# A change to a kernel

A Trainium2 kernel in raw Bass. Each change is traced through the code before it is run; then its result is given, and at the end why.

## The inputs

From the reference program:

~~~python
kernel_name = 'mk_decoder_postln_d1_seqx_r4_98a34b'
~~~

The reference program's inputs, by name, type and shape:

~~~text
x: float32 [4, 512, 256]
ctx_1024: float32 [4, 512, 256]
L0_attn_w_in: float32 [128, 256]
L0_attn_w_out: float32 [256, 128]
L0_attn_w_gate: float32 [256, 256]
L0_attn_b_gate: float32 [256]
L0_attn_log_decay: float32 [64]
L0_attn_frequency: float32 [64]
L0_attn_coupling: float32 [4, 16, 16]
L0_attn_w_mlp1: float32 [1024, 256]
L0_attn_b_mlp1: float32 [1024]
L0_attn_w_mlp2: float32 [256, 1024]
L0_attn_b_mlp2: float32 [256]
L0_attn_ln1_g: float32 [256]
L0_attn_ln1_b: float32 [256]
L0_attn_ln2_g: float32 [256]
L0_attn_ln2_b: float32 [256]
L0_xattn_wq_w: float32 [256, 256]
L0_xattn_wq_b: float32 [256]
L0_xattn_wk_w: float32 [256, 256]
L0_xattn_wk_b: float32 [256]
L0_xattn_wv_w: float32 [256, 256]
L0_xattn_wv_b: float32 [256]
L0_xattn_wo_w: float32 [256, 256]
L0_xattn_wo_b: float32 [256]
L0_ffn_Wr: float32 [48, 256]
L0_ffn_W1: float32 [48, 4, 256, 256]
L0_ffn_b1: float32 [48, 4, 256]
L0_ffn_W2: float32 [48, 4, 256, 64]
L0_ffn_b2: float32 [48, 4, 64]
~~~

## The kernel

This version passes the check below. Parts that the changes do not touch are left out, as marked.

~~~python
from contextlib import ExitStack
import numpy as np
import concourse.bass as bass
from concourse import mybir
F32 = mybir.dt.float32
BF16 = mybir.dt.bfloat16
U32 = mybir.dt.uint32
I32 = mybir.dt.int32
ALU = mybir.AluOpType
ACT = mybir.ActivationFunctionType
AX = mybir.AxisListType
P = 128
B, T, D = 4, 512, 256
TT = T // P
KT = D // P
NK = 64
C = 64
NCH = T // C
CH, CK = 4, 16
MLP = 1024
MT = MLP // P
NH, HD = 16, 16
GH = 4
NG = NH // GH
NPC = 3
# ... lines 26 to 31 stand in the diff
VW = 32
E, S = 48, 4
M2 = 256
KO = D // S
CAP = int(1.5 * B * T / E)
NP = E // 2
RING = 6
APART = 18
KEPT = 2
SUMS_IN = [(0, 1), (2, 7), (3, 4), (5, 6)]
W1C = 2 * KT * S * M2
W2C = 2 * S * (M2 // P) * KO
ARENA = 21120
EPS = 1e-5
# ... lines 46 to 49 left out
LAST_IN_BANK = [max(n + 1 for n in range(NG * NSH) if n % 3 == u) for u in range(3)]
# ... lines 51 to 53 left out
MID = 2
def _cut(tiles, cuts):
    banks = [(i, n, heads) for i in tiles
             for n, heads in enumerate(SHARED_Q[i], sum(len(q) for q in SHARED_Q[:i]))]
    return banks[:cuts[0]], banks[cuts[0]:cuts[1]], banks[cuts[1]:]
SCORED = [_cut(tiles, cuts) for tiles, cuts in zip(TILES_OF, CUTS)]
TASKS = {
    (0, 0): ([("query_in", 0, 1), ("query_in", 1, 1)], [], [], []),
    (0, 2): ([], [("bias", 0, 0)], [], []),
    (0, 3): ([], [("query", 0, 1)], [("query", 1, 1)], [("heads", 1, -1)]),
    (1, 0): ([("key", 0, 1)], [], [], []),
    (1, 1): ([("output", 0, -1)], [("split_q", 0, 1)], [("key", 1, 1)], []),
    (1, 3): ([], [], [("output", 1, -1), ("split_k", 0, 1)], [("stats", 0, -1)]),
    (2, 0): ([("value", 0, 1)], [], [], []),
# ... lines 68 to 74 stand in the diff
HIDDEN = (4, 5, 0, 1)
TWO_PI_HI = 6.28125
TWO_PI_LO = 2 * np.pi - 6.28125
ROUND = 12582912.0
V_G1, V_B1, V_G2, V_B2, V_BM, V_DEC, V_FRQ, V_K, V_Q = 0, 2, 4, 6, 8, 16, 17, 18, 20
VCOLS = 22
R_GATE, R_M2, R_V, R_O = (256 * n for n in range(4))
RCOLS = 4 * 256
class Signal:
    def __init__(self, sem, per, unit=1):
        self.s, self.per, self.unit = sem, per, unit
    def now(self, b, k):
        return (b * self.per + (self.per + k)) * self.unit
    def before(self, b, k):
        return (b * self.per + k) * self.unit
def build(nc, x, ctx_in, w_in, w_gate, w_out, coupling, w_mlp1, w_mlp2, w_q, w_kv, w_o, w_r,
          vecs, rows, b1, b2, experts, out):
    x2_rows = nc.dram_tensor("x2_rows", (B * T, D), F32, kind="Internal").ap()
    sums = nc.dram_tensor("sums", (4 * B * T, D), F32, kind="Internal").ap()
    b2_rows = nc.dram_tensor("b2_rows", (NP, NPC, 2, D), BF16, kind="Internal").ap()
    pieces = nc.dram_tensor("pieces", (2, NPC, KT, P, T), BF16, kind="Internal").ap()
    stack = ExitStack()
    with stack:
        def sb(name, shape, dt=F32):
            return stack.enter_context(nc.sbuf_tensor(name, shape, dt))
        def sem(name):
            return stack.enter_context(nc.semaphore(name))
        def signal(name, per, unit=1):
            return Signal(sem(name), per, unit)
        PS = stack.enter_context(nc.psum_tensor("PS", [P, 8 * 512], F32))
        def bank(n, k=1):
            return PS[:, n * 512:(n + k) * 512]
        X = sb("X", [P, B * TT, D])
        Y = sb("Y", [P, B * TT, D])
        A = sb("arena", [P, ARENA])
        ring_a = sb("ring_a", [P, 3, W1C + W2C])
        ident = sb("ident", [P, P])
        identb = sb("identb", [P, P], BF16)
        cos_t = sb("cos_t", [P, C])
        sin_t = sb("sin_t", [P, C])
        sin_u = sb("sin_u", [P, C])
        vec = sb("vec", [P, VCOLS])
        row = sb("row", [P, 6 * D])
        wq_s = sb("wq_s", [P, KT, D])
        wkv_s = sb("wkv_s", [P, KT, 2 * D])
        wo_s = sb("wo_s", [P, KT, D])
        wr_s = sb("wr_s", [P, KT, 64])
        stats = sb("stats", [P, TT, 6])
        mv = sb("mv", [P, TT, 2])
        ve = sb("ve", [P, TT])
        rstd = sb("rstd", [P, TT])
        mhalf = sb("mhalf", [P, TT])
# ... lines 127 to 133 stand in the diff
        used = [0]
        def carve(n):
            a = used[0]
            used[0] += n
            assert used[0] <= ARENA, used
            return A[:, a:a + n]
        wm1_s = carve(KT * MLP).rearrange("p (k n) -> p k n", k=KT)
        wm2_s = carve(MT * D).rearrange("p (k n) -> p k n", k=MT)
        xT2 = carve(KT * T).rearrange("p (k n) -> p k n", k=KT)
        xn = carve(TT * D).rearrange("p (t n) -> p t n", t=TT)
        wi_s = carve(KT * P).rearrange("p (k n) -> p k n", k=KT)
        wg_s = carve(KT * D).rearrange("p (k n) -> p k n", k=KT)
        wc_s = carve(D)
        wout_s = carve(D)
# ... lines 148 to 166 left out
        QTs = carve(NH * T // 2).bitcast(BF16).rearrange("p (h n) -> p h n", h=NH)
        pbs = carve(2 * GH * T)
        pb = [pbs[:, n * GH * T:(n + 1) * GH * T].rearrange("p (h n) -> p h n", h=GH)
# ... lines 170 to 175 left out
        kp = carve(NPC * KT * T // 2).bitcast(BF16).rearrange("p (c k n) -> p c k n", c=NPC, k=KT)
# ... lines 177 to 179 left out
        qp = over[:, 0:NPC * KT * T // 2].bitcast(BF16)\
            .rearrange("p (c k n) -> p c k n", c=NPC, k=KT)
        qr = over[:, NPC * KT * T // 2:NPC * KT * T // 2 + KT * T]\
# ... lines 183 to 189 left out
        assert NPC * KT * T // 2 + KT * T <= W1C
# ... lines 191 to 221 left out
        pair_of = yr[0:2 * NPC, 2432:2496].bitcast(BF16)
# ... lines 223 to 225 left out
        b2_s = [x_flat[0:2 * NPC, 2048 + n * D:2048 + n * D + D // 2].bitcast(BF16)
                for n in range(RING)]
        b2_f = over[0:E, W1C:W1C + D]
        b2_p = over[0:E, W1C + D:W1C + D + NPC * D // 2].bitcast(BF16)\
            .rearrange("p (c n) -> p c n", c=NPC)
        flat = [m[:, :, :].rearrange("p k n -> p (k n)") for m in (wkv_s, wq_s, wo_s)] + [row]
        free = [(m, a) for m in flat for a in range(0, m.shape[1], D)]
        def reuse():
            m, a = free.pop(0)
# ... lines 235 to 283 left out
        kpr = signal("kpr", KT)
        qpr = signal("qpr", KT)
        ksa = signal("ksa", KT + 1)
        ksd = signal("ksd", KT + 1)
        qsa = signal("qsa", KT + 1)
        qsd = signal("qsd", KT + 1)
        k_out = signal("k_out", 1, 16)
        q_out = signal("q_out", 1, 16)
        kq_in = [signal(f"kq_in{g}", NRD, 16) for g in range(NG)]
        ones = sem("ones")
        owns = sem("owns")
        vpr = signal("vpr", 2)
        vev = signal("vev", 2)
        smm = signal("smm", NG * NSH)
# ... lines 298 to 304 stand in the diff
        pvs = signal("pvs", NG * TT)
        oev = signal("oev", NG)
        otp = signal("otp", NG)
        odv = signal("odv", NG * 2)
        o2t = signal("o2t", KT)
        o2e = signal("o2e", KT)
        omm = signal("omm", 2)
        ln4 = signal("ln4", 2 + 3 * TT)
        rs4 = signal("rs4", 2)
        x2t = signal("x2t", KT)
        x2e = signal("x2e", KT)
        lgm = signal("lgm", 1)
        lge = signal("lge", 1)
        x2o = signal("x2o", 2, 16)
# ... lines 319 to 347 left out
        three = sem("three")
        fjoin = sem("fjoin")
        flast = sem("flast")
        fnorm = sem("fnorm")
        fstat = sem("fstat")
        fvar = sem("fvar")
        froot = sem("froot")
        fout = sem("fout")
        stored = sem("stored")
        vset = sem("vset")
        pool_held = sem("pool_held")
        dve_held = sem("dve_held")
        offs = sem("offs")
        b2_in = sem("b2_in")
# ... lines 362 to 368 stand in the diff
            return bank(b - 1, 2).rearrange("p (t d) -> p t d", d=D)
        def logit_rows(b):
            return slice(64, P) if isinstance(b, int) and b >= 2 else slice(0, 64)
        def chain(p):
            return (p % 2, p // 2) if p < APART else (0, p - APART // 2)
        x_v = x.rearrange("b (t p) d -> b p t d", p=P)
        ctx_v = ctx_in.rearrange("b (k p) t -> b p k t", p=P)
        pieces_v = [pieces[n].rearrange("c k p t -> p c k t") for n in range(2)]
        out_v = out.rearrange("b (t p) d -> p (b t) d", p=P)
        x2_v = x2_rows.rearrange("(p b t) d -> b p t d", p=P, b=B)
        sums_v = sums.rearrange("(a p b t) d -> a b p t d", p=P, b=B, a=4)
        sums_all = sums.rearrange("(a p n) d -> a p n d", p=P, a=4)
        def wide(ap, n):
            return ap.unsqueeze(1).to_broadcast([ap.shape[0], n, ap.shape[1]])
        spare_banks = [5, 7]
        score_banks, exp_banks = (0, 1, 2), (3, 4)
        def spare(k):
            return bank(spare_banks[k % 2])
        def slots(b, do, first=False, last=False):
            for g in range(NG):
                prev = (b, g - 1) if g > 0 else None if first else (b - 1, NG - 1)
                then = (b, g + 1) if g + 1 < NG else None if last else (b + 1, 0)
# ... lines 391 to 398 left out
        late = [(name, 0, k) for *_, name, k, ahead in IN_TIME if name == "value" and ahead > 0]
        finish = [(name, B - 1, k) for *_, name, k, ahead in IN_TIME if ahead < 0]
        halves = (slice(0, NK), slice(NK, P)), (slice(NK, P), slice(0, NK))
        block = stack.enter_context(nc.Block())
        @block.sync
        def _(sp):
# ... lines 405 to 415 left out
            sp.dma_start(row[:, R_M2:RCOLS], rows[:, R_M2:].to_broadcast([P, RCOLS - R_M2]))\
# ... lines 417 to 435 left out
            sp.wait_ge(consts, CONSTS)
            for a in range(1, 4):
                sp.dma_start(sums_all[a], wide(zrow[:], B * TT)).then_inc(zsum, 16)
# ... lines 439 to 453 left out
            def key_out(b):
                sp.wait_ge(ksd.s, ksd.now(b, KT + 1))
                sp.dma_start(pieces_v[0], kp).then_inc(k_out.s, 16)
            def query_out(b):
                sp.wait_ge(qsd.s, qsd.now(b, KT + 1))
                sp.dma_start(pieces_v[1], qp).then_inc(q_out.s, 16)
            def pieces_in(b, g, n, dst, runs, landed):
                heads = slice(GH * g, GH * g + GH)
                at = GH * (g % 2)
                if g == 0:
                    sp.wait_ge(landed.s, landed.now(b, 1))
                for r, c in enumerate(runs):
                    part = pieces[n, c, g // 2].rearrange("(d h) t -> d h t", d=HD)[:, at:at + GH, :]\
                        .rearrange("d h t -> d (h t)")
                    sp.dma_start(dst[HD * r:HD * r + HD, heads, :].rearrange("p h t -> p (h t)"),
# ... lines 469 to 472 left out
            def queries_in(b, g):
                sp.wait_ge(stm.s, stm.before(b, (g + 1) * NSH))
                pieces_in(b, g, 1, QTs, Q_PIECES, q_out)
            def outputs(b):
                sp.wait_ge(ln4.s, ln4.now(b, 2 + 3 * TT))
# ... lines 478 to 483 left out
            sp.wait_ge(b2_split, 2 * NPC - 1)
            for c in range(NPC):
# ... lines 486 to 489 left out
            sp.wait_ge(b2_out, 16 * NPC)
# ... lines 491 to 546 left out
            for b in range(B):
                tiles = slice(b * TT, (b + 1) * TT)
# ... lines 549 to 565 left out
        @block.gpsimd
        def _(pool):
            for g in (rs1, res, rs2, rs3):
                pool.sem_inc(g.s, g.per)
            pool.sem_inc(yrot.s, yrot.per + 1)
            step = [0]
            def const(ins):
                step[0] += 1
                ins.then_inc(consts, 1)
            def settle():
                pool.wait_ge(consts, step[0])
            const(pool.memset(ident[:], 0.0))
            const(pool.memset(identb[:], 0.0))
            const(pool.memset(causal[:], 0.0))
# ... lines 580 to 585 stand in the diff
                const(pool.affine_select(out=m[:], in_=m[:], compare_op=ALU.not_equal, fill=1.0,
                                         base=0, pattern=[[-1, P]], channel_multiplier=1))
            const(pool.affine_select(out=causal[:], in_=causal[:],
                                     compare_op=ALU.is_ge, fill=NEG, base=0,
                                     pattern=[[-1, P]], channel_multiplier=1))
            settle()
            const(pool.memset(decay.rearrange("p (n c) -> p n c", c=C)[:, :, C - 1:C], 0.0))
            def root(norm, rs, b, k):
                pool.wait_ge(norm.s, norm.now(b, k))
                pool.sem_inc(pool_held, 1)
                pool.tensor_scalar(ve[:], mv[:, :, 1], EPS, None, ALU.add).then_inc(rs.s, 1)
                pool.wait_ge(rs.s, rs.now(b, 1))
                pool.tensor_tensor(rstd[:], ve[:], mhalf[:], ALU.pow).then_inc(rs.s, 1)
            def rotated(b):
# ... lines 600 to 602 left out
                pool.tensor_tensor(yc.rearrange("p (n c) -> p n c", c=C), y3,
                                   wide(cos_t[:], NCH), ALU.mult).then_inc(yrot.s, 1)
            def ahead(b):
# ... lines 606 to 612 left out
                pool.tensor_tensor(xb, xb, wide(row[:, R_M2:R_M2 + D], TT), ALU.add)\
# ... lines 614 to 630 left out
            for c in range(NPC):
                pool.tensor_copy(b2_p[:, c, :], b2_f).then_inc(b2_split, 1)
                pool.wait_ge(b2_split, 2 * c + 1)
                if c + 1 < NPC:
                    pool.tensor_tensor(b2_f, b2_f, b2_p[:, c, :], ALU.subtract)\
# ... lines 636 to 644 left out
            for g in range(NG):
                if g == 2:
                    pool.wait_ge(m2.s, m2.now(B - 1, 1))
                pool.tensor_copy(KTs[SK:SX, GH * g:GH * g + GH, :],
                                 own[SK:SX, :].unsqueeze(2).to_broadcast([SX - SK, GH, T]))\
                    .then_inc(ones, 1)
            pool.wait_ge(ones, NG)
# ... lines 652 to 655 left out
            def with_bias(b):
# ... lines 657 to 659 left out
                pool.tensor_tensor(xb, xb, wide(row[:, R_O:R_O + D], TT), ALU.add)\
                    .then_inc(xob.s, 1)
            def pool_slot(b, g, j, prev, then, *steps):
                pool.wait_ge(exq.s, exq.now(b, g * NSH + FIRST[j] + len(SHARED[j])))
                pool.sem_inc(pool_held, 1)
                pool.affine_select(out=pb[j % 2][:, :, 0:P], in_=pb[j % 2][:, :, 0:P],
                                   compare_op=ALU.is_ge, fill=0.0, base=0,
                                   pattern=[[0, GH], [1, P]], channel_multiplier=-1)\
                    .then_inc(msk.s, 1)
                for name, c, k in steps[0] + steps[1] + steps[2] + steps[3]:
                    if name == "bias":
                        with_bias(c)
                    elif name == "stats":
                        root(ln4, rs4, c, 2 + 2 * TT)
# ... lines 674 to 677 left out
            root(ln4, rs4, B - 1, 2 + 2 * TT)
# ... lines 679 to 684 left out
            for c in range(NPC):
# ... lines 686 to 689 left out
            lo = slice(0, 64)
# ... lines 691 to 732 left out
            for b in range(2):
                tiles = slice(b * TT, (b + 1) * TT)
# ... lines 735 to 739 left out
            for b in range(B - 1):
                tiles = slice(b * TT, (b + 1) * TT)
# ... lines 742 to 748 left out
                pool.tensor_tensor(fshift[:, tiles], fmv[:, tiles, 0], frstd[:, tiles], ALU.mult)\
                    .then_inc(froot, 1)
                pool.wait_ge(froot, 4 * b + 3)
                pool.tensor_scalar(fshift[:, tiles], fshift[:, tiles], -1.0, None, ALU.mult)\
                    .then_inc(froot, 1)
            last = slice((B - 1) * TT, B * TT)
# ... lines 755 to 758 left out
            pool.tensor_tensor(fshift[:, last], fshift[:, last], frstd[:, last], ALU.mult)\
                .then_inc(froot, 1)
        @block.vector
        def _(dve):
# ... lines 763 to 778 left out
            def norm(sig, rs, src, dst, first, b, before=None):
                tile = lambda t: src[:, first + t, :]
                dve.wait_ge(rs.s, rs.now(b, 2))
                if before is not None:
                    dve.wait_ge(*before)
                for t in range(TT):
                    dve.tensor_scalar(dst(t), tile(t),
                                      mv[:, t, 0:1], rstd[:, t:t + 1],
                                      ALU.subtract, ALU.mult).then_inc(sig.s, 1)
# ... lines 788 to 797 left out
            dve.wait_ge(consts, CONSTS)
            dve.wait_ge(w_vec, 16)
            link(dve.tensor_copy(ph, ph_i))
            link(dve.tensor_scalar(ph, ph, vec[:, V_FRQ:V_FRQ + 1], None, ALU.mult))
            turns, angle = rot2[:, 0:2 * C], rot2[:, 2 * C:4 * C]
            sine, cosine = slice(0, C), slice(C, 2 * C)
            for at, turn in (sine, 0.0), (cosine, 0.25):
                link(dve.tensor_scalar(turns[:, at], ph, float(1 / (2 * np.pi)), turn, ALU.mult,
                                       ALU.add))
            link(dve.tensor_scalar(turns, turns, ROUND, ROUND, ALU.add, ALU.subtract))
            norm(ln1, rs1, X, lambda t: xn1[:, t, :], 0, 0, (xt1.s, xt1.before(0, 1)))
            by_turn = lambda m: m.rearrange("p (n c) -> p n c", c=C)
            link(dve.scalar_tensor_tensor(by_turn(angle), by_turn(turns), -TWO_PI_HI, wide(ph, 2),
                                          ALU.mult, ALU.add))
            link(dve.scalar_tensor_tensor(angle, turns, -TWO_PI_LO, angle, ALU.mult, ALU.add))
# ... lines 813 to 815 left out
            assert step[0] == ANGLES, step
            dve.wait_ge(trig, 1)
            link(dve.tensor_scalar(decay, decay, mag, None, ALU.mult))
            assert step[0] == SETUP, step
            def rotate(b):
                ps0 = bank(2).rearrange("p (n c) -> p n c", c=C)
                dve.wait_ge(beta.s, beta.now(b, 1))
                dve.tensor_tensor(rot.rearrange("p (n c) -> p n c", c=C), ps0,
                                  wide(cos_t[:], NCH), ALU.mult).then_inc(rots.s, 1)
                for to, at in halves:
                    dve.tensor_tensor(rot2.rearrange("p (n c) -> p n c", c=C)[to], ps0[at],
                                      wide(sin_u[at, :], NCH), ALU.mult).then_inc(rots.s, 1)
# ... lines 828 to 831 left out
                dve.tensor_tensor_scan(ysc[:, ::-1], decay[:, ::-1], rot[:, ::-1], 0.0,
                                       ALU.mult, ALU.add).then_inc(rots.s, 1)
# ... lines 834 to 837 left out
            def crossed(b):
                dve.wait_ge(rots.s, rots.now(b, 6))
                y3, ys3 = (m.rearrange("p (n c) -> p n c", c=C) for m in (ysc, ys))
                for to, at in halves:
                    dve.tensor_tensor(ys3[to], y3[at], wide(sin_t[at, :], NCH), ALU.mult)\
                        .then_inc(yrot.s, 1)
            def both_parts(b):
                dve.wait_ge(rots.s, rots.now(b, 6))
                y3, yc3, ys3 = (m.rearrange("p (n c) -> p n c", c=C) for m in (ysc, yc, ys))
                dve.tensor_tensor(yc3, y3, wide(cos_t[:], NCH), ALU.mult).then_inc(yrot.s, 1)
                dve.wait_ge(trig, 7)
                for to, at in halves:
                    dve.tensor_tensor(ys3[to], y3[at], wide(sin_t[at, :], NCH), ALU.mult)\
# ... lines 851 to 854 left out
            def gate_in(b):
# ... lines 856 to 858 left out
                dve.tensor_tensor(gz, bank(6, 2).rearrange("p (t n) -> p t n", t=TT),
                                  wide(row[:, R_GATE:R_GATE + D], TT), ALU.add)\
                    .then_inc(gpre.s, 1)
            def gate_out(b):
                dve.wait_ge(gact.s, gact.now(b, 1))
                dve.wait_ge(hmm.s, hmm.now(b, 1))
                dve.tensor_tensor(hg, bank(2, 2).rearrange("p (t n) -> p t n", t=TT), gz,
                                  ALU.mult).then_inc(hgs.s, 1)
# ... lines 867 to 893 left out
                ln_mid(b)
            ln_in_statistics(1)
            dve.wait_ge(trig, 5)
            rotate(0)
            both_parts(0)
            gate_in(0)
            ln_in_norm(1)
            gate_out(0)
            residual(0)
            ln_mid(0)
            with dve.Fori(0, B - 2) as b:
                recurrence(b + 1)
                ln_out(b)
                ln_out_norm(b)
# ... lines 908 to 914 stand in the diff
                              .rearrange("p (h c) -> p h c", h=GH), AX.X, ALU.add)\
                .then_inc(owns, 1)
            dve.wait_ge(res.s, res.now(B - 1, 1))
            def rest(read, done, parts, left, bias):
                def step(b, m):
                    dve.wait_ge(read.s, read.now(b, m + 1))
                    dve.wait_ge(done.s, done.before(b, KT + 1))
                    dve.scalar_tensor_tensor(left[:, m, :], spare(m), vec[:, bias + m:bias + m + 1],
                                             parts[:, 0, m, :], ALU.add, ALU.subtract)\
                        .then_inc(done.s, 1)
                return step
            def last_piece(read, done, parts, left):
                def step(b, k):
                    dve.wait_ge(read.s, read.now(b, KT + 1))
                    dve.wait_ge(done.s, done.now(b, KT))
                    dve.tensor_tensor(parts[:, 2], left, parts[:, 1], ALU.subtract)\
                        .then_inc(done.s, 1)
                return step
            def dve_value(b, m):
# ... lines 934 to 937 left out
                for t in range(TT):
                    ins = dve.tensor_tensor(Vb[:, t, 8 * m:8 * m + 8, 0:HD],
                                            spare(m)[:, t * P:(t + 1) * P]
                                            .rearrange("p (h d) -> p h d", d=HD), bias, ALU.add)
                ins.then_inc(vev.s, 1)
            def maxima(group, banks):
                for i, u, heads in banks:
                    b, g = group
                    w = (i + 1) * P
                    if u == 0:
                        dve.wait_ge(mneg.s, mneg.now(b, 4 * (g - 1)) if g >= 2
                                    else mneg.before(b, 4 * (NG + g - 1)))
                    dve.wait_ge(smm.s, smm.now(b, g * NSH + u + 1))
                    dve.tensor_reduce(Mx[:, g % 2, i, heads[0]:heads[-1] + 1],
# ... lines 952 to 970 stand in the diff
                if g == 0:
                    dve.wait_ge(o2t.s, o2t.before(b, KT))
                dve.reciprocal(rden[:], o[:, :, :, HD]).then_inc(odv.s, 1)
                dve.wait_ge(odv.s, odv.now(b, 2 * g + 1))
                dve.tensor_tensor(
                    otok[:, :, g * GH * HD:(g + 1) * GH * HD]
                    .rearrange("p t (h v) -> p t h v", h=GH), o[:, :, :, 0:HD],
                    rden[:].unsqueeze(3).to_broadcast([P, TT, GH, HD]), ALU.mult)\
                    .then_inc(odv.s, 1)
            def dve_output(b, m):
                dve.wait_ge(omm.s, omm.now(b, m + 1))
                dve.wait_ge(xob.s, xob.now(b, 1))
                dve.wait_ge(x2o.s, x2o.before(b, 2))
                dve.wait_ge(x2t.s, x2t.before(b, KT))
                dve.tensor_tensor(x2b[:, 2 * m:2 * m + 2, :],
                                  spare(m).rearrange("p (t n) -> p t n", t=2),
                                  X[:, bass.ds(b * TT + 2 * m, 2), :], ALU.add).then_inc(ln4.s, 1)
            def dve_stats(b, k):
                dve.wait_ge(ln4.s, ln4.now(b, 2))
                statistics(ln4, x2b, 0, b, 2)
            def dve_norm(b, k):
                norm(ln4, rs4, x2b, lambda t: x2b[:, t, :], 0, b)
            dve_steps = {"key": rest(ksa, ksd, kp, kr, V_K), "query": rest(qsa, qsd, qp, qr, V_Q),
                         "value": dve_value, "split_k": last_piece(ksa, ksd, kp, kr),
                         "split_q": last_piece(qsa, qsd, qp, qr), "output": dve_output,
                         "stats": dve_stats, "norm": dve_norm}
            def dve_do(steps):
                for name, c, k in steps:
                    if name in dve_steps:
                        dve_steps[name](c, k)
            def dve_slot(b, g, j, prev, then, *steps):
                shares = SCORED[j] if then is not None else ([], [], [])
                of = len(SHARED[j])
                half = len(shares[0]) * min(MID, of) // of
                maxima(then, shares[0][:half])
                dve_do(steps[0])
                maxima(then, shares[0][half:])
                if j == 0 and prev is not None:
# ... lines 1009 to 1014 stand in the diff
                    negate(*then)
                dve_do(steps[3])
            spare_banks[:] = 2, 3
            dve_do(early + middle + late)
            ln_out(B - 1)
            spare_banks[:] = 5, 7
            for share in SCORED:
# ... lines 1022 to 1027 stand in the diff
                slots(b, dve_slot)
            slots(B - 1, dve_slot, last=True)
            divide(B - 1, NG - 1)
            for m in range(2):
                dve.wait_ge(omm.s, omm.now(B - 1, m + 1))
                if m == 0:
                    dve.wait_ge(xob.s, xob.now(B - 1, 1))
                    dve.wait_ge(x2o.s, x2o.before(B - 1, 2))
                    dve.wait_ge(x2t.s, x2t.before(B - 1, KT))
                pair = slice(2 * m, 2 * m + 2)
                dve.tensor_tensor(x2b[:, pair, :], bank(m).rearrange("p (t n) -> p t n", t=2),
                                  X[:, (B - 1) * TT + 2 * m:(B - 1) * TT + 2 * m + 2, :], ALU.add)\
                    .then_inc(ln4.s, 1)
                dve.wait_ge(ln4.s, ln4.now(B - 1, 3 * m + 1))
                for t in range(2 * m, 2 * m + 2):
                    dve.bn_stats(stats[:, t, :], x2b[:, t, :]).then_inc(ln4.s, 1)
            dve.wait_ge(ln4.s, ln4.now(B - 1, 2 + TT))
            for t in range(TT):
                dve.bn_aggr(mv[:, t, :], stats[:, t, :]).then_inc(ln4.s, 1)
            dve_norm(B - 1, 0)
            dve.wait_ge(x2t.s, x2t.now(B - 1, KT))
            dve.tensor_copy(x2T[:, 1, :], spare(1)).then_inc(x2e.s, 1)
# ... lines 1050 to 1063 left out
            lo = slice(0, 64)
            tile_of = far_v
            then(dve.tensor_scalar(tile_of, top_i, float(1 / P), 0.5 / P - 0.5, ALU.mult, ALU.add))
            then(dve.tensor_scalar(tile_of, tile_of, ROUND, ROUND, ALU.add, ALU.subtract))
            then(dve.scalar_tensor_tensor(top_f, tile_of, 1.0 / (B * TT) - P, top_i, ALU.mult,
                                          ALU.add))
            then(dve.tensor_scalar(far_i[lo, :], top_f[64:P, ::-1], 0.5, None, ALU.add))
            then(dve.tensor_tensor(sel_i[lo, :], top_f[lo, :], far_i[lo, :], ALU.subtract))
            dve.wait_ge(far_in, 1)
            then(dve.tensor_tensor(pick[lo, :], top_v[lo, :], near_v[lo, :], ALU.is_ge))
            then(dve.tensor_tensor(sel_i[lo, :], sel_i[lo, :], pick[lo, :], ALU.mult))
# ... lines 1075 to 1077 left out
            then(dve.tensor_scalar(smx[lo, 1:2], top_v[lo, 0:1], near_v[lo, CAP - 1:CAP], -1.0,
                                   ALU.max, ALU.mult))
# ... lines 1080 to 1082 left out
            then(dve.tensor_scalar(icol, rows_at, float(B * TT), None, ALU.mult))
            assert steps[0] == ROWS, steps
            dve.wait_ge(offs, 4)
            then(dve.tensor_scalar(jcf, rows_at, float(B * TT), off, ALU.mult, ALU.add))
# ... lines 1087 to 1091 left out
            then(dve.tensor_scalar(sel_v[lo, :], sel_v[lo, :], smx[lo, 3:4], None, ALU.mult))
# ... lines 1093 to 1101 left out
            def hidden_bias(p):
                for a in range(2):
# ... lines 1104 to 1106 left out
                    dve.tensor_tensor(
# ... lines 1108 to 1110 left out
                        .rearrange("p e c a -> p (e c a)").unsqueeze(2).to_broadcast([P, 8, CAP]),
                        ALU.add).then_inc(hbs.s, 1)
            def weigh(p, u, free):
                dve.wait_ge(y2m.s, y2m.now(p, 1))
                if free is not None:
                    dve.wait_ge(*free)
                dve.tensor_scalar(ye[u % RING], bank(5 + u % 2)[:, 0:D], wcol[:, bass.ds(p, 1)],
                                  None, ALU.mult).then_inc(yws.s, 1)
            def choose(p):
# ... lines 1120 to 1122 left out
                for h, first in enumerate((off, far_off)):
                    half = slice(h * B * TT // 2, (h + 1) * B * TT // 2)
# ... lines 1125 to 1154 left out
            def four(b):
                tiles = slice(b * TT, (b + 1) * TT)
# ... lines 1157 to 1182 left out
            last = slice((B - 1) * TT, B * TT)
            dve.wait_ge(fvar, B * TT)
            dve.tensor_scalar(fve[:, last], fmv[:, last, 1], EPS, None, ALU.add).then_inc(flast, 1)
            dve.tensor_scalar(fshift[:, last], fmv[:, last, 0], -1.0, None, ALU.mult)\
                .then_inc(flast, 1)
            dve.wait_ge(froot, 4 * (B - 1) + 1)
            for t in range(B * TT - 2, B * TT):
                dve.tensor_scalar(X[:, t, :], final_sum(B - 1, t % TT), fmv[:, t, 0:1],
                                  frstd[:, t:t + 1], ALU.subtract, ALU.mult).then_inc(fnorm, 1)
        @block.scalar
        def _(act):
# ... lines 1194 to 1198 left out
            act.dma_start(row[:, R_GATE:R_GATE + D],
                          rows[:, R_GATE:R_GATE + D].to_broadcast([P, D])).then_inc(w_gate_s, 16)
# ... lines 1201 to 1225 left out
            act.wait_ge(setup, ANGLES)
            act.activation(cos_t[:], ys[:, C:2 * C], ACT.Sin).then_inc(trig, 1)
            upper, lower = slice(0, NK), slice(NK, P)
# ... lines 1229 to 1233 left out
            act.activation(wc_s, bank(0)[:, 0:D], ACT.Copy).then_inc(wc_mm, 1)
# ... lines 1235 to 1247 left out
            for g in (xte, ksa, qsa, nte, exq, oev, o2e, x2e, lge):
                act.sem_inc(g.s, g.per)
            act.wait_ge(res.s, res.now(B - 1, 1))
            def plain(written, read, dst):
                def step(b, k):
                    act.wait_ge(written.s, written.now(b, k + 1))
                    act.activation(dst[:, k, :], spare(k), ACT.Copy).then_inc(read.s, 1)
                return step
            def first_piece(made, read, sent, parts, bias):
                def step(b, m):
                    act.wait_ge(made.s, made.now(b, m + 1))
                    act.wait_ge(sent.s, sent.before(b, 1))
                    act.activation(parts[:, 0, m, :], spare(m), ACT.Identity,
                                   bias=vec[:, bias + m:bias + m + 1]).then_inc(read.s, 1)
                return step
            def middle_piece(done, read, parts, left):
                def step(b, k):
                    act.wait_ge(done.s, done.now(b, KT))
                    act.activation(parts[:, 1], left, ACT.Copy).then_inc(read.s, 1)
                return step
            def act_logits(b, k):
                act.wait_ge(lgm.s, lgm.now(b, 1))
                at = b % 2 if isinstance(b, int) else b
                act.activation(LG2[logit_rows(b), bass.ts(at, T)], spare(0)[logit_rows(b), :],
# ... lines 1272 to 1281 stand in the diff
                for n, heads in enumerate(SHARED[j], FIRST[j]):
                    if n == FIRST[j]:
                        act.wait_ge(pvs.s, pvs.now(b, t - 1) if t >= 2
                                    else pvs.before(b, NG * TT + t - 1))
                    act.wait_ge(stm.s, stm.now(b, g * NSH + n + 1))
                    act.activation(
                        pb[j % 2][:, heads[0]:heads[-1] + 1, 0:w],
                        bank(exp_banks[(g * NSH + n) % 2])[:, 0:len(heads) * w]
                        .rearrange("p (h n) -> p h n", h=len(heads)),
                        ACT.Exp, scale=float(HD) ** -0.5).then_inc(exq.s, 1)
                    yield n - FIRST[j] + 1
            def group_out(b, g):
                act.wait_ge(otp.s, otp.now(b, g) if g > 0 else otp.before(b, NG))
                act.wait_ge(pvs.s, pvs.now(b, TT * (g + 1)))
                act.activation(oTs, bank(6), ACT.Copy).then_inc(oev.s, 1)
            act_steps = {"query_in": plain(xtp, xte, aT),
                         "key": first_piece(kpr, ksa, k_out, kp, V_K),
                         "query": first_piece(qpr, qsa, q_out, qp, V_Q),
                         "split_k": middle_piece(ksd, ksa, kp, kr),
                         "split_q": middle_piece(qsd, qsa, qp, qr),
                         "heads": plain(o2t, o2e, oT2), "turn": plain(x2t, x2e, x2T),
# ... lines 1303 to 1307 left out
            def act_slot(b, g, j, prev, then, *steps):
                if j == 0 and prev is not None:
# ... lines 1310 to 1314 left out
                if j == TT - 1 and then is not None:
# ... lines 1316 to 1330 left out
            group_out(B - 1, NG - 1)
            act_do([("heads", B - 1, 1), ("turn", B - 1, 0), ("logits", B - 1, 0)])
# ... lines 1333 to 1337 left out
            def tokens(p):
                act.wait_ge(xgt.s, xgt.now(p, 1))
                act.wait_ge(h1m.s, h1m.before(p, 2))
                act.activation(xgT.rearrange("p k n -> p (k n)"), bank(0)[:, 0:KT * P], ACT.Copy)\
                    .then_inc(xge.s, 1)
            def first_half(p):
                act.wait_ge(h1m.s, h1m.now(p, 1))
                act.wait_ge(htm.s, htm.before(p, 1))
                act.activation(HB[:, 0:512], bank(1), ACT.Copy).then_inc(hea.s, 1)
# ... lines 1347 to 1384 left out
        def _(pe):
            for g in (xt1, beta, hmm, xt2, m1, m2):
                pe.sem_inc(g.s, g.per)
            def run_idle(n, at):
                for _ in range(n):
                    pe.matmul(bank(at), identb[:], wide(ident[:].bitcast(BF16), 2), start=True,
# ... lines 1391 to 1403 left out
            def project(b, free=None):
# ... lines 1405 to 1410 left out
                if free is not None:
# ... lines 1412 to 1450 left out
            pe.wait_ge(consts, CONSTS)
# ... lines 1452 to 1468 left out
                expand(b, range(MT))
                mix(b + 1)
                pe.wait_ge(gpre.s, gpre.now(b + 1, 1))
                shrink(b, range(TT))
                turn_1(b + 2)
                turn_2(b + 1)
                project(b + 2, ln3.now(b, 1))
            expand(B - 2, range(MT))
            mix(B - 1)
            pe.wait_ge(gpre.s, gpre.now(B - 1, 1))
            shrink(B - 2, range(TT))
            turn_2(B - 1)
            for g in (xtp, kpr, qpr, vpr, smm, ntp, stm, pvs, otp, o2t, omm, x2t, lgm):
# ... lines 1482 to 1490 stand in the diff
                for t in range(TT):
                    mm = pe.transpose(o[:, t * P:(t + 1) * P], src[:, t, k * P:(k + 1) * P],
                                      ident[:])
                return mm
            def pe_query_in(b, k):
                if k == 0:
                    pe.wait_ge(xs_in.s, xs_in.now(b, 1))
                turned(take(k, xte, xte.now(b, k + 1)), xs, k).then_inc(xtp.s, 1)
            def projected(o, xt, w, m):
                for t in range(2):
                    for k in range(KT):
                        mm = pe.matmul(o[:, t * D:(t + 1) * D],
                                       xt[:, k, (2 * m + t) * P:(2 * m + t + 1) * P], w[:, k, :],
# ... lines 1504 to 1509 left out
            def pe_key(b, m):
                pe.wait_ge(c_in[b % 2].s, c_in[b % 2].now(b // 2, 1))
                pe_features(take(m, ksd, ksd.now(b, m + 1)), wkv_s[:, :, m * P:(m + 1) * P], cTs[b % 2])\
                    .then_inc(kpr.s, 1)
            def pe_query(b, m):
                pe.wait_ge(xte.s, xte.now(b, KT))
                pe_features(take(m, qsd, qsd.now(b, m + 1)), wq_s[:, :, m * P:(m + 1) * P], aT)\
                    .then_inc(qpr.s, 1)
            def pe_value(b, m):
                pe.wait_ge(c_in[b % 2].s, c_in[b % 2].now(b // 2, 1))
                o = take(m, vev, vev.now(b, m + 1))
# ... lines 1521 to 1526 left out
            def scores(group, banks):
                for i, u, heads in banks:
# ... lines 1529 to 1531 left out
                        pe.wait_ge(kq_in[g].s, kq_in[g].now(b, NRD))
                    if u >= 3 or g > 0:
                        pe.wait_ge(mxs.s, mxs.now(b, NSH * g + u - 2))
                    else:
                        pe.wait_ge(mxs.s, mxs.before(b, LAST_IN_BANK[u]))
                    o = bank(score_banks[(g * NSH + u) % 3])
                    pe.matmul(o[:, 0:len(heads) * w].rearrange("p (h n) -> p h n", h=len(heads))
                              [:, :, i * P:w], identb[:], wide(causal[:], len(heads)),
                              start=True, stop=False, skip_group_check=True)
                    for a, h in enumerate(heads):
                        mm = pe.matmul(o[:, a * w:(a + 1) * w],
                                       QTs[0:SK, g * GH + h, i * P:(i + 1) * P],
                                       KTs[0:SK, g * GH + h, 0:w], start=False, stop=True,
                                       skip_group_check=True)
# ... lines 1546 to 1561 stand in the diff
                        pe.wait_ge(exq.s, exq.before(b, NG * NSH + n - 1))
                    for a, h in enumerate(heads):
                        mm = pe.matmul(bank(exp_banks[(g * NSH + n) % 2])[:, a * w:(a + 1) * w],
                                       KTs[0:SX, g * GH + h, j * P:(j + 1) * P],
                                       QTs[0:SX, g * GH + h, j * P:T], start=True, stop=True)
                    mm.then_inc(stm.s, 1)
                    yield
            def values(b, g, j):
                pe.wait_ge(msk.s, msk.now(b, g * TT + j + 1))
                if j == 0:
                    pe.wait_ge(oev.s, oev.now(b, g) if g > 0 else oev.before(b, NG))
                    if g % 2 == 0:
                        pe.wait_ge(vev.s, vev.now(b, g // 2 + 1))
                for h in range(GH):
                    mm = pe.matmul(bank(6)[VW * h:VW * (h + 1), j * P:T], Vb[:, j, g * GH + h, :],
# ... lines 1577 to 1579 left out
            def heads_out(b, g):
                pe.wait_ge(oev.s, oev.now(b, g + 1))
                o = take(1, odv, odv.now(b, 2 * g + 2))
# ... lines 1583 to 1585 left out
            def pe_heads(b, k):
                pe.wait_ge(odv.s, odv.now(b, NG * (k + 1)))
                turned(take(k, o2e, o2e.now(b, k + 1)), otok, k).then_inc(o2t.s, 1)
            def pe_output(b, m):
                pe.wait_ge(o2e.s, o2e.now(b, KT))
                projected(take(m, ln4, ln4.now(b, m + 1)), oT2, wo_s, m).then_inc(omm.s, 1)
            def pe_turn(b, k):
                pe.wait_ge(ln4.s, ln4.now(b, 2 + 3 * TT))
                turned(take(k, x2e, x2e.now(b, k + 1)), x2b, k).then_inc(x2t.s, 1)
            def pe_logits(b, k):
                pe.wait_ge(x2e.s, x2e.now(b, KT))
                o = take(0, lge, lge.now(b, 1))
# ... lines 1598 to 1601 left out
            pe_steps = {"query_in": pe_query_in, "key": pe_key,
                        "query": pe_query, "value": pe_value, "heads": pe_heads,
# ... lines 1604 to 1608 left out
            def output_half(k):
                pe.wait_ge(o2e.s, o2e.now(B - 1, k + 1))
                if k == 0:
                    pe.wait_ge(mxs.s, mxs.now(B - 1, NSH * NG))
# ... lines 1613 to 1620 left out
            def pe_slot(b, g, j, prev, then, *steps):
                shares = SCORED[j] if then is not None else ([], [], [])
# ... lines 1623 to 1628 left out
                if j == 0 and prev is not None:
# ... lines 1630 to 1633 left out
                if j == TT - 1 and then is not None:
# ... lines 1635 to 1641 left out
                if then is None and j == TT - 2:
# ... lines 1643 to 1664 left out
            pe.wait_ge(ones, NG)
# ... lines 1666 to 1670 left out
            heads_out(B - 1, NG - 1)
# ... lines 1672 to 1676 left out
            o = [take(k, x2e, x2e.now(B - 1, KT)) for k in range(KT)]
            for t in range(TT):
                pe.wait_ge(ln4.s, ln4.now(B - 1, 2 + 2 * TT + t + 1))
# ... lines 1680 to 1691 left out
            for a in range(2):
                half = slice(32 * a, 32 * a + 32)
# ... lines 1694 to 1698 left out
            for a in range(2):
                half = slice(32 * a, 32 * a + 32)
# ... lines 1701 to 1757 left out
            def join_part(b, n, part):
                rows_of = slice(b * TT + 2 * n, b * TT + 2 * n + 2)
                return pe.matmul(bank(SUMS_IN[b][n]), ident[:],
                                 part[:, rows_of, :].rearrange("p t d -> p (t d)"),
                                 start=False, stop=(part is X), skip_group_check=True)
            pe.wait_ge(offs, 3 + NPC)
# ... lines 1764 to 1808 left out
def kernel(**inputs):
# ... lines 1810 to 1816 left out
    by_part = lambda m: m.reshape(KT, 2 * GH, HD, -1).swapaxes(1, 2).reshape(m.shape)
# ... lines 1818 to 1825 left out
    arrays = {
# ... lines 1827 to 1840 left out
        "rows": np.concatenate([w("attn_b_gate"), w("attn_b_mlp2"),
# ... lines 1842 to 1853 left out
~~~

## The check

Each version is built for the chip and then run in the instruction-level simulator with its race detector on. The run must end, and the outputs must be finite and agree with the reference within bounds. A version can fail by a data race, a semaphore race, a deadlock, NaN or inf, wrong values, a read of memory that it has not written, or a refusal by the build. The simulator fills memory that was never written with NaN and refuses most reads of bytes that still belong to an earlier tile.

## Change 1, to the kernel above

~~~diff
--- before.py
+++ after.py
@@ -26,6 +26,7 @@
 NPR = 6
 SK = NPR * HD
 SX = SK + GH * NPC
+SN = SK - 32
 K_PIECES = (0, 1, 2, 0, 1, 0)
 Q_PIECES = (0, 0, 0, 1, 1, 2)
 NRD = len(K_PIECES) + len(Q_PIECES)
@@ -68,7 +69,7 @@
     (2, 1): ([], [("norm", 0, -1)], [], [("heads", 0, 0)]),
     (2, 3): ([], [("turn", 0, -1), ("turn", 1, -1)], [], []),
     (3, 0): ([("logits", 0, -1)], [], [], []),
-    (3, 3): ([("value", 1, 1)], [], [], []),
+    (3, 3): ([], [], [("value", 1, 1)], []),
 }
 IN_TIME = sorted((g + NG * -ahead, j, n, m, name, k, ahead) for (g, j), lists in TASKS.items()
                  for n, names in enumerate(lists) for m, (name, k, ahead) in enumerate(names))
@@ -127,7 +128,7 @@
         causal = sb("causal", [P, P], BF16)
         Mx = sb("Mx", [P, 2, TT, GH])
         Mr = sb("Mr", [P, TT, GH])
-        nst = sb("nst", [P, 2, TT, GH, NPC], BF16)
+        nst = sb("nst", [P, 2, TT, 2, SK - SN], BF16)
         own = sb("own", [P, GH])
         zrow = sb("zrow", [P, D])
         rden = sb("rden", [P, TT, GH])
@@ -298,7 +299,8 @@
         mxs = signal("mxs", NG * NSH)
         mneg = signal("mneg", NG * 4)
         ntp = signal("ntp", NG)
-        nte = signal("nte", NG * 2)
+        nte = signal("nte", NG)
+        nted = signal("nted", NG * 2)
         stm = signal("stm", NG * NSH)
         exq = signal("exq", NG * NSH)
         msk = signal("msk", NG * TT)
@@ -362,7 +364,7 @@
         b2_split = sem("b2_split")
         b2_out = sem("b2_out")
         VALUES, CHOSEN, SHIFTED, ROWS, WEIGHED, TOPK = 22, 31, 33, 34, 39, 40
-        CONSTS, SETUP, ANGLES = 11, 10, 9
+        CONSTS, SETUP, ANGLES = 12, 10, 9
         def final_sum(b, t):
             at = bank(SUMS_IN[b][t // 2])
             return at[:, (t % 2) * D:(t % 2 + 1) * D]
@@ -580,6 +582,7 @@
             const(pool.memset(mhalf[:], -0.5))
             const(pool.memset(zrow[:], 0.0))
             const(pool.memset(decay, 1.0))
+            const(pool.memset(nst[:], 0.0))
             const(pool.iota(ph_i, pattern=[[1, C]], base=0, channel_multiplier=0))
             settle()
             for m in (ident, identb):
@@ -908,7 +911,7 @@
             recurrence(B - 1, then=False)
             ln_out(B - 2)
             ln_out_norm(B - 2)
-            for g in (vev, ksd, qsd, mxs, mneg, odv, ln4):
+            for g in (vev, ksd, qsd, mxs, mneg, nted, odv, ln4):
                 dve.sem_inc(g.s, g.per)
             dve.wait_ge(rows_in, 16)
             dve.tensor_reduce(own[SK:SX, :], ident[SK:SX, SK:SX]
@@ -952,19 +955,30 @@
                                       bank(score_banks[(g * NSH + u) % 3])[:, 0:len(heads) * w]
                                       .rearrange("p (h n) -> p h n", h=len(heads)),
                                       AX.X, ALU.max).then_inc(mxs.s, 1)
+            def twin(g, c):
+                return nst[:, g % 2, :, :, 0:SX - SK]\
+                    .rearrange("p i d (h c) -> p i d h c", c=NPC)[:, :, :, :, c]
             def negate(b, g):
-                m, d = Mx[:, g % 2], nst[:, g % 2]
+                m = Mx[:, g % 2]
+                twice_m, twice_r = (v.unsqueeze(2).to_broadcast([P, TT, 2, GH]) for v in (m, Mr[:]))
+                d = [twin(g, c) for c in range(NPC)]
                 dve.wait_ge(mxs.s, mxs.now(b, NSH * (g + 1)))
                 dve.wait_ge(ntp.s, ntp.now(b, g - 1) if g >= 2 else ntp.before(b, NG + g - 1))
-                dve.tensor_scalar(d[:, :, :, 0], m, -1.0, None, ALU.mult).then_inc(mneg.s, 1)
+                dve.tensor_scalar(d[0], twice_m, -1.0, None, ALU.mult).then_inc(mneg.s, 1)
                 dve.wait_ge(mneg.s, mneg.now(b, 4 * g + 1))
-                dve.scalar_tensor_tensor(Mr[:], m, -1.0, d[:, :, :, 0], ALU.mult, ALU.subtract)\
+                dve.scalar_tensor_tensor(Mr[:], m, -1.0, d[0][:, :, 0, :], ALU.mult, ALU.subtract)\
                     .then_inc(mneg.s, 1)
-                dve.scalar_tensor_tensor(d[:, :, :, 1], m, -1.0, d[:, :, :, 0], ALU.mult,
-                                         ALU.subtract).then_inc(mneg.s, 1)
+                dve.wait_ge(mneg.s, mneg.now(b, 4 * g + 2))
+                dve.tensor_copy(d[1], twice_r).then_inc(mneg.s, 1)
                 dve.wait_ge(mneg.s, mneg.now(b, 4 * g + 3))
-                dve.tensor_tensor(d[:, :, :, 2], Mr[:], d[:, :, :, 1], ALU.subtract)\
-                    .then_inc(mneg.s, 1)
+                dve.tensor_tensor(d[2], twice_r, d[1], ALU.subtract).then_inc(mneg.s, 1)
+            def dve_minus_max(b, g):
+                rows = slice(SK, SX)
+                dve.wait_ge(ntp.s, ntp.now(b, g + 1))
+                negated = spare(0).bitcast(BF16)[SN:SN + SX - SK, 0:T]
+                dve.tensor_copy(QTs[rows, GH * g + 1, :], negated).then_inc(nted.s, 1)
+                dve.tensor_copy(QTs[rows, GH * g + 2:GH * g + 4, :], wide(negated, 2))\
+                    .then_inc(nted.s, 1)
             def divide(b, g):
                 o = spare(1).rearrange("p (t h v) -> p t h v", t=TT, h=GH)
                 dve.wait_ge(otp.s, otp.now(b, g + 1))
@@ -1009,6 +1023,8 @@
                     divide(*prev)
                 dve_do(steps[1])
                 maxima(then, shares[1])
+                if j == TT - 1 and then is not None:
+                    dve_minus_max(*then)
                 dve_do(steps[2])
                 maxima(then, shares[2])
                 if j == 2 and then is not None:
@@ -1022,6 +1038,7 @@
                 for banks in share:
                     maxima((0, 0), banks)
             negate(0, 0)
+            dve_minus_max(0, 0)
             ln_out_norm(B - 1)
             slots(0, dve_slot, first=True)
             for b in range(1, B - 1):
@@ -1272,10 +1289,8 @@
                                ACT.Copy).then_inc(lge.s, 1)
             def minus_max(b, g):
                 act.wait_ge(ntp.s, ntp.now(b, g + 1))
-                for m in range(2):
-                    act.activation(QTs[SK:SX, GH * g + 2 * m:GH * g + 2 * m + 2, :],
-                                   wide(spare(0).bitcast(BF16)[SK:SX, 0:T], 2), ACT.Copy)\
-                        .then_inc(nte.s, 1)
+                act.activation(QTs[SK:SX, GH * g, :], spare(0).bitcast(BF16)[SK:SX, 0:T], ACT.Copy)\
+                    .then_inc(nte.s, 1)
             def exponentials(b, g, j):
                 w = T - j * P
                 t = g * TT + j
@@ -1482,9 +1497,12 @@
                 pe.sem_inc(g.s, g.per)
             pe.wait_ge(w_att, 16 * 4)
             read_by = {0: None, 1: None}
+            negated_by_dve = []
             def take(k, sig, value):
                 if read_by[k % 2] is not None:
                     pe.wait_ge(*read_by[k % 2])
+                if k % 2 == 0 and negated_by_dve:
+                    pe.wait_ge(nted.s, negated_by_dve.pop())
                 read_by[k % 2] = (sig.s, value)
                 return spare(k)
             def turned(o, src, k):
@@ -1546,16 +1564,20 @@
                     mm.then_inc(smm.s, 1)
             def minus_max(b, g):
                 pe.wait_ge(mneg.s, mneg.now(b, 4 * (g + 1)))
-                o = take(0, nte, nte.now(b, 2 * g + 2)).bitcast(BF16)
+                o = take(0, nte, nte.now(b, g + 1)).bitcast(BF16)
+                negated_by_dve.append(nted.now(b, 2 * g + 2))
                 for i in range(TT):
-                    mm = pe.transpose(o[SK:SX, i * P:(i + 1) * P],
-                                      nst[:, g % 2, i].rearrange("p h c -> p (h c)"), identb[:])
+                    mm = pe.transpose(o[SN:SX, i * P:(i + 1) * P],
+                                      nst[:, g % 2, i].rearrange("p d n -> p (d n)")[:, 0:SX - SN],
+                                      identb[:])
                 mm.then_inc(ntp.s, 1)
             def shifted(b, g, j):
                 w = T - j * P
                 for n, heads in enumerate(SHARED[j], FIRST[j]):
-                    if j == 0 and heads[0] % 2 == 0:
-                        pe.wait_ge(nte.s, nte.now(b, 2 * g + heads[0] // 2 + 1))
+                    if j == 0 and heads[0] == 0:
+                        pe.wait_ge(nte.s, nte.now(b, g + 1))
+                    elif j == 0 and heads[0] < 3:
+                        pe.wait_ge(nted.s, nted.now(b, 2 * g + heads[0]))
                     if n >= 2 or g > 0:
                         pe.wait_ge(exq.s, exq.now(b, g * NSH + n - 1))
                     else:
~~~

### Trace

1. Hunks in order.
- `SN = SK - 32`: SK = 96, SX = 108, SN = 64.
- TASKS (3,3): `("value", 1, 1)` moves from list 0 to list 2.
- `nst` becomes [P, 2, 4, 2, 32] bf16, which is 1024 B per partition against 192 B.
- `nte` has per 4; new signal `nted` has per 8.
- CONSTS is 12, with a Pool memset of `nst`.
- DVE pre-increments `nted`.
- `twin`, `negate` and `dve_minus_max` are new or rewritten. The calls sit in `dve_slot` at j == 3 and after `negate(0, 0)`.
- ACT `minus_max` copies only head GH*g.
- PE: `take` adds a wait on `nted`, the transposes write rows 64..107, and `shifted` has new waits.

2. Constant count. Pool has 6 original memsets and 1 new one, then iota (8), two affine_selects (10), the causal one (11) and the decay strip (12). CONSTS = 12 agrees. `settle` uses `step[0]`, so it follows by itself. DVE and PE both run `wait_ge(consts, CONSTS)` before they touch `nst`.

3. Space. X and Y take 32768 B, the arena 84480 and ring_a 3*5120*4 = 61440. The remaining printed tensors bring the sum to about 198 KB, against about 212,992 usable bytes. The 832 B of growth fits.

4. Layout of `nst`. Does each row of the transpose land where the mask expects it? `twin` takes columns 0:12 as (h c), so column = 3h + c, in both copies d = 0 and d = 1. Flattened as (d n), copy 0 is columns 0..11, columns 12..31 are padding, and copy 1 is columns 32..43. The slice `[:, 0:SX - SN]` is 0:44. Output rows `o[SN:SX]` are 64..107, so copy 0 lands on 64..75 and copy 1 on 96..107. `own[SK:SX]` reduces the identity over c with the same (h c) order. The padding is written by the new memset and never again, so no NaN enters the transpose.

5. Arithmetic of `negate`. d[0] = bf16(-m), doubled by broadcast. Mr = -m - d0 in fp32. d[1] = bf16(Mr), where the old code rounded the same expression directly. d[2] = Mr - d[1]. The three pieces have the same values as before. Output and broadcast shapes are all [P, 4, 2, 4], three free dims. The Mr operation uses `d[0][:, :, 0, :]`, shape [P, 4, 4], against m of [P, 4, 4].

6. Order inside `negate`. Increments of `mneg` are 1 (d0), 2 (Mr), 3 (copy) and 4 (d2). The copy waits for 4g+2, so Mr has landed; d2 waits for 4g+3. That is four increments per group, matching per = NG*4 and PE's `mneg.now(b, 4 * (g + 1))`. Next group's Mr write waits for `4*g+1` of its own group, which on this one in-order engine comes after the previous d2. The write of `nst[:, g % 2]` waits for `ntp.now(b, g-1)`, that is, transposes through group g-2. `maxima` reuses Mx[g%2] after `mneg.now(b, 4*(g-1))`, when group g-2 is through.

7. Is the transpose legal? A data operand [128, 44] gives an output starting at partition 64, spanning quadrants 2 and 3, with bf16 out and 128 columns (an even unit-step run from an aligned word). Its `first_mm` clears bits of bank 5 in quadrants 2 and 3 only; for every group after (0, 0) nothing there is in mid-accumulation, since `take(0, ...)` has waited for the earlier user's reader.

8. ACT reads `spare(0)[96:108]` and DVE reads `[64:76]` of the same bank, perhaps together. Is that a collision? The Trainium skill's PSUM page says the error needs the same bank and the same 32-partition quadrant, and that different quadrants of one bank measured clean. ACT is in quadrant 3 and DVE in quadrant 2, so the two copies in `nst` are what separates them. Both wait for `ntp.now(b, g + 1)`, raised by the last transpose; matmuls complete in order.

9. DVE operands: a bf16 PSUM read of [12, 512], one tensor input, output SBUF bf16 at partition 96. Both starts are multiples of 32 and the span is 12. `wide(negated, 2)` is [12, 2, 512], matching heads GH*g+2 and GH*g+3. Head GH*g+1 has its own copy and ACT has GH*g. All four heads are covered with no overlap.

10. Semaphore values. ACT pre-increments `nte` by per = 4 and adds one per group, so `nte.now(b, g+1)` = 4b+4+g+1 is exact. DVE pre-increments `nted` by 8 and adds two per group. For (0,0): head 1 needs 9 and head 2 needs 10. For (1,2): pre 8 + 8 + 4 = 20 before, head 1 needs 21, head 2 needs 22. For (3,3): final value 8+24+8 = 40 = `now(3, 8)`. At j = 0 a head is 512 fp32 columns, one full bank, so the lists are single heads 0, 1, 2, 3. Head 3 is covered by the wait at head 2, since one instruction writes both. Later j come later on PE.

11. Reuse of spare(0). Can PE overwrite bank 5 while DVE still reads it? `take` pops the saved `nted.now(b, 2g+2)` on the next even take and waits for it, besides `nte` in `read_by`. `append` comes after `take` inside `minus_max`, so a call does not wait on itself, and the list holds at most one entry. The printed batch loop on DVE is a Python range, and `c_in[b % 2]` needs an int on PE.

12. WAR on QTs rows 96..107. The last readers are `shifted(b-1, g, *)` on PE. The transpose of (b, g) is a later PE instruction whose `ntp` increment follows their completion. Query DMAs write only rows 0..95.

13. Does the new DVE wait close a cycle? DVE blocks on `ntp` in slot j = 3 before lists 2 and 3. PE's transpose needs `mneg`, done at j == 2, and the previous spare(0) reader. In (0,3) that reader is query 0, list 1, done by DVE first. In (1,3) it is output 0 from (1,1). In (2,3) it is turn 0, read by ACT. In (3,3) it is logits, also read by ACT. A PE placement after list 3 in (0,3) would hang: heads 1 takes spare(1) and needs query 1 from DVE list 2. Lines 1635 to 1641 are left out, so PE's position is not printed; the printed `if` for j == TT-1 sits well before the end of `pe_slot`.

14. Moved value. In (3,3) it takes spare(1), now after `dve_minus_max` on DVE. Its first users are g = 2 of the next batch and the next spare(1) take, both later. Its sort key keeps it after value 0 (group 2-4), so the prelude order is unchanged. The Vb guard in lines 934 to 937 is left out, but a later issue only relaxes it.

15. Prelude. `dve_minus_max(0, 0)` precedes `ln_out_norm(B - 1)`. PE's first transposes need scores and `mneg`; no printed wait ties them to that norm. The earlier contents of bank 5 were read by ACT before `negate`, hence before `mneg`.

16. Weighing. No printed fault is found. The riskiest new access is DVE's read of bank 5 beside ACT's, closed by the quadrant split through `[SN:SN + SX - SK, 0:T]` and by the wait `pe.wait_ge(nted.s, negated_by_dve.pop())`. The residual risk is a deadlock through PE's unseen slot order. The forecast is a pass.

Verdict before the run: it passes the check (chance of passing: 86 in 100).

### Result

The version passed the check. It also gave the right result on a Trainium2 chip.

## Why change 1 passed

A near version failed with a data race:

~~~text
PsumBankConflict: PSUM bank conflict (core 0): Activation READ(PS) and the earlier DVE READ(PS) both use PSUM bank 5, partitions 96-127, and nothing orders them: the earlier instruction is DVE instruction #226 and engine Activation is only synchronized with DVE instructions through #224.
Prior Instruction I-1947 : DVE TensorCopy out=[dt.bfloat16@arena_set+4064256:[[42240, 12], [1, 1024]]] in=[dt.bfloat16@PS_set+791552:[[8192, 12], [0, 2], [1, 512]]]  update:S[nted]++1
[cut]
~~~

From that version to this one (the hunks that bear on the fault; 2 others are left out):

~~~diff
--- before.py
+++ after.py
@@ -27,4 +27,5 @@
 SK = NPR * HD
 SX = SK + GH * NPC
+SN = SK - 32
 K_PIECES = (0, 1, 2, 0, 1, 0)
 Q_PIECES = (0, 0, 0, 1, 1, 2)
@@ -128,5 +129,5 @@
         Mx = sb("Mx", [P, 2, TT, GH])
         Mr = sb("Mr", [P, TT, GH])
-        nst = sb("nst", [P, 2, TT, GH, NPC], BF16)
+        nst = sb("nst", [P, 2, TT, 2, SK - SN], BF16)
         own = sb("own", [P, GH])
         zrow = sb("zrow", [P, D])
@@ -954,21 +956,25 @@
                                       .rearrange("p (h n) -> p h n", h=len(heads)),
                                       AX.X, ALU.max).then_inc(mxs.s, 1)
+            def twin(g, c):
+                return nst[:, g % 2, :, :, 0:SX - SK]\
+                    .rearrange("p i d (h c) -> p i d h c", c=NPC)[:, :, :, :, c]
             def negate(b, g):
-                m, d = Mx[:, g % 2], nst[:, g % 2]
+                m = Mx[:, g % 2]
+                twice_m, twice_r = (v.unsqueeze(2).to_broadcast([P, TT, 2, GH]) for v in (m, Mr[:]))
+                d = [twin(g, c) for c in range(NPC)]
                 dve.wait_ge(mxs.s, mxs.now(b, NSH * (g + 1)))
                 dve.wait_ge(ntp.s, ntp.now(b, g - 1) if g >= 2 else ntp.before(b, NG + g - 1))
-                dve.tensor_scalar(d[:, :, :, 0], m, -1.0, None, ALU.mult).then_inc(mneg.s, 1)
+                dve.tensor_scalar(d[0], twice_m, -1.0, None, ALU.mult).then_inc(mneg.s, 1)
                 dve.wait_ge(mneg.s, mneg.now(b, 4 * g + 1))
-                dve.scalar_tensor_tensor(Mr[:], m, -1.0, d[:, :, :, 0], ALU.mult, ALU.subtract)\
+                dve.scalar_tensor_tensor(Mr[:], m, -1.0, d[0][:, :, 0, :], ALU.mult, ALU.subtract)\
                     .then_inc(mneg.s, 1)
-                dve.scalar_tensor_tensor(d[:, :, :, 1], m, -1.0, d[:, :, :, 0], ALU.mult,
-                                         ALU.subtract).then_inc(mneg.s, 1)
+                dve.wait_ge(mneg.s, mneg.now(b, 4 * g + 2))
+                dve.tensor_copy(d[1], twice_r).then_inc(mneg.s, 1)
                 dve.wait_ge(mneg.s, mneg.now(b, 4 * g + 3))
-                dve.tensor_tensor(d[:, :, :, 2], Mr[:], d[:, :, :, 1], ALU.subtract)\
-                    .then_inc(mneg.s, 1)
+                dve.tensor_tensor(d[2], twice_r, d[1], ALU.subtract).then_inc(mneg.s, 1)
             def dve_minus_max(b, g):
                 rows = slice(SK, SX)
                 dve.wait_ge(ntp.s, ntp.now(b, g + 1))
-                negated = spare(0).bitcast(BF16)[rows, 0:T]
+                negated = spare(0).bitcast(BF16)[SN:SN + SX - SK, 0:T]
                 dve.tensor_copy(QTs[rows, GH * g + 1, :], negated).then_inc(nted.s, 1)
                 dve.tensor_copy(QTs[rows, GH * g + 2:GH * g + 4, :], wide(negated, 2))\
@@ -1562,6 +1568,7 @@
                 negated_by_dve.append(nted.now(b, 2 * g + 2))
                 for i in range(TT):
-                    mm = pe.transpose(o[SK:SX, i * P:(i + 1) * P],
-                                      nst[:, g % 2, i].rearrange("p h c -> p (h c)"), identb[:])
+                    mm = pe.transpose(o[SN:SX, i * P:(i + 1) * P],
+                                      nst[:, g % 2, i].rearrange("p d n -> p (d n)")[:, 0:SX - SN],
+                                      identb[:])
                 mm.then_inc(ntp.s, 1)
             def shifted(b, g, j):
~~~

The weakest place is bank 5 after the transposes. ACT and DVE both leave `ntp.now(b, g + 1)` together, both read `spare(0)`, and no semaphore orders one read against the other. What separates them is the quadrant: ACT reads `[SK:SX, 0:T]`, partitions 96 to 107, and DVE reads `[SN:SN + SX - SK, 0:T]`, partitions 64 to 75. The Trainium skill's PSUM page decides the case: two engines collide on the same bank and 32-partition quadrant, two reads included, while different quadrants of one bank ran clean.

The near version used `[rows, 0:T]` on DVE. Its message names that overlap: a DVE TensorCopy with input offset 791552 = 96 * 8192 + 5 * 1024, so partition 96, bank 5, 12 partitions, against an Activation read of bank 5, partitions 96-127, with nothing ordering them.

The split gives right values only because the rows exist twice. `nst` holds two copies 32 columns apart, `twin` writes both, and the transpose to `o[SN:SX]` puts columns 0 to 11 on partitions 64 to 75 and columns 32 to 43 on 96 to 107. Before this change ACT alone read these rows, so no second reader could collide.

The trace in hindsight. The forecast was right. Step 8 decided it, with steps 4 and 7 showing that both row sets are written. Recounted: columns 0:44, `nst` 1024 B, CONSTS 12, `nted` 21 and 22 for (1,2), 40 at the end. Step 13 left PE's slot order open because those lines are left out; the run ended, so it does not hang. Step 14 left the Vb guard open in the same way; the pass shows no race there. Step 15's "The earlier contents of bank 5 were read by ACT before `negate`" rests on PE prelude lines that are not printed.

To carry over. When a PSUM read done by one engine is split between ACT and DVE, compare bank and 32-partition quadrant of both reads: two reads in one quadrant need an order, and moving one to another quadrant needs the data written there as well.
